# A change to a kernel

A Trainium2 kernel in raw Bass for eight cores. Each change is traced through the code before it is run; then its result is given, and at the end why.

## The inputs

From the reference program:

~~~python
kernel_name = 'mk_flamingo_gated_d1_seqx_r2_fdb9d1'
~~~

The reference program's inputs, by name, type and shape, before any split over the cores:

~~~text
x: float32 [2, 1024, 2048]
ctx_4096: float32 [2, 2048, 2048]
g_xattn: float32 [1]
g_ffn: float32 [1]
L0_xattn_x1_scale: float32 [1]
L0_xattn_x1_zp: float32 [1]
L0_xattn_x2_scale: float32 [1]
L0_xattn_x2_zp: float32 [1]
L0_ffn_qweight: int32 [8, 2048, 64]
L0_ffn_lut4: float32 [2048, 16]
L0_ffn_lut8: float32 [2048, 256]
L0_ffn_bias: float32 [2048]
~~~

## The kernel

This version passes the check below. Parts that the changes do not touch are left out, as marked.

~~~python
import numpy as np
import concourse.bass as bass
from concourse import mybir
from contextlib import ExitStack
F32 = mybir.dt.float32
F16 = mybir.dt.float16
I32 = mybir.dt.int32
I16 = mybir.dt.int16
U8 = mybir.dt.uint8
ALU = mybir.AluOpType
ACT = mybir.ActivationFunctionType
AX = mybir.AxisListType
P = 128
CORES, B, S, D = 8, 2, 1024, 2048
TOK = 512
COLS = 1024
NT = TOK // P
KT = D // P
NC = 512
CH = D // NC
KP = 4
PIECES = KT // KP
OT = COLS // P
UNITS = 2 * OT
UI = D // 2
HALVES = 2 * NT
ROWS = 4
BANKS = 4
FILL = 4
WORDS = D // 32
LEVELS = 16
LEAVES = LEVELS // 2
SELECTS = LEAVES - 1
LAST = UNITS - 1
BATCHES = OT // 2
EPS = 1e-5
MID = 128.0
BIT0_AFTER = (1, 5, 9)
PAIRS = ((0, 1), (2, 3))
Q1_BANKS = (2, 3, 4, 5, 2, 5, 3, 5)
ORDER = ([(0, t) for t in range(NT)] + [(1, t) for t in range(NT)] + [(c, t) for pair in PAIRS for c in (2, 3) for t in pair])
ROWS_AFTER = {(5, 3): (0, 1), (5, 4): (2, 3), (6, 5): (4, 5), (6, 6): (6, 7)}
Y_BANKS = 2
AHEAD = 3
PAIRED = 4
TOP = 1024.0
TOP_WORD = float(np.array([0x64006400], np.int32).view(np.float32)[0])
QUAD = 32
FILL_AFTER = {9: 8, 12: 9, 15: 10, 18: 11, 20: 12, 24: 13, 26: 14, 28: 15}
SUBTRACT_AFTER = {8: 7} | {half + 1: m for half, m in FILL_AFTER.items() if m != UNITS - 1}
SQUARES = tuple((t, part) for pair in PAIRS for part in range(2) for t in pair)
X1_AFTER = {0: (0, 1), 2: (2, 3), 3: (4, 5), 5: (6, 7)}
X1_OUT_AFTER = {5: (0, 1), 6: (2, 3), 7: (4, 5), 8: (6, 7)}
EARLY = 12
Y_AFTER = {6: 0, 7: 1, 9: 2, 10: 3, 12: 4, 13: 5}
NSCALE = 1024.0
BITS = 0x01010101
LEAF_ORDER = ((0, 0), (1, 1), (3, 2), (2, 3), (5, 4), (7, 5), (6, 6), (4, 7))
def act_leaves(n):
    return (0, 3) if n >= 9 else (0,) if n == 0 else ()
def pool_leaves(n):
    return [i for i, _ in LEAF_ORDER if i not in act_leaves(n)]
def act_made(n, i):
    return sum(len(act_leaves(m)) for m in range(n)) + act_leaves(n)[::-1].index(i) + 1
def pool_made(n, i):
    return sum(len(pool_leaves(m)) for m in range(n)) + pool_leaves(n).index(i) + 1
class Count:
    def __init__(self):
        self.n = 0
    def tick(self):
        self.n += 1
        return self.n
def build(nc, x, ctx, par6, qplanes, lut4, bias, out):
    es = ExitStack()
    with es:
        def sb(name, shape, dt):
            return es.enter_context(nc.sbuf_tensor(name, shape, dt))
        def pb(name, shape, dt):
            return es.enter_context(nc.psum_tensor(name, shape, dt))
        def sem(name):
            return es.enter_context(nc.semaphore(name))
# ... lines 82 to 113 left out
        ident32 = sb("ident32", [P, P], F32)
        negative = sb("negative", [P, P], F16)
# ... lines 116 to 128 left out
        NEG_VAR, ROOT, HALF, GAIN = range(4)
        off = sb("off", [P, NT], F32)
        INV, ERR, RSTD, MEAN_R, SQ_EPS, SUM = range(6)
# ... lines 132 to 140 left out
        tp = pb("tp", [P, 2, NC], F32)
# ... lines 142 to 162 left out
        w_full, w_hi, w_rest, w_out = sem("w_full"), sem("w_hi"), sem("w_rest"), sem("w_out")
# ... lines 164 to 169 left out
        b0_ready, masks_made = sem("b0_ready"), sem("masks_made")
        act_leaf_made, pool_leaf_made, selected = sem("act_leaf_made"), sem("pool_leaf_made"), sem("selected")
        f_done, y_scaled, y_ready, y_last = sem("f_done"), sem("y_scaled"), sem("y_ready"), sem("y_last")
        out_done = [sem("out_done0"), sem("out_done1")]
        def select_parts(n):
            return (slice(0, UI // 2), slice(UI // 2, UI)) if n == LAST else (slice(0, UI),)
        def w_blocks(n, v, e):
            k = 8 * (n % 2)
            return wT(n // 2)[:, k + v.start:k + v.stop, e]
        def w_banks(v):
            return tp[:, :, :].rearrange("p v (k m) -> p (v k) m", m=P)[:, v]
        def first_leaf(n):
            return leaf[:, 0] if n % AHEAD == 0 else leaf0[:, n % AHEAD - 1]
        def wT(o):
            return wT_lower[:, o] if o < OT // 2 else wT_upper[:, o - OT // 2]
        def nth(c, t):
            return ORDER.index((c, t)) + 1
        def bank(c, t):
            return acc[:, t] if c < 2 else acc[:, 2 * (c - 2) + t % 2]
        def q1_bank(n):
            v = Q1_BANKS[n]
            return acc_half[:, v] if v < BANKS else tp_half[:, v - BANKS]
        def n_banks(n):
            pair = tp[:, :, :] if n % 2 else acc[:, 2 * (n // ROWS):2 * (n // ROWS) + 2]
            return pair.rearrange("p v (s m) -> p (v s) m", m=P)
        def row_slot(n):
            return rown[:, n % 2 if n < ROWS else n % ROWS]
        def n_part(n, e, s=slice(0, 8)):
            t, u = n // 2, n % 2
            return nT[:, :, e, t * P:(t + 1) * P].rearrange("p (s u) m -> p u s m", u=2)[:, u, s]
        def b0_bytes(n):
            o, h = n // 2, n % 2
            v = b0[:, (o // 2) % 2, o % 2, 4 * h:4 * h + 4].rearrange("p s w -> p (s w)")
            return v.bitcast(U8)
        block = es.enter_context(nc.Block())
        @block.sync
        def _(sp):
            sp.dma_start(par[:, :], par6.partition_broadcast(P)).then_inc(par_in, 16)
            sp.dma_start(lut[:, :, :], lut4.rearrange("(t p) v -> p t v", p=P)).then_inc(lut_in, 16)
            def load_planes(g):
                sp.dma_start(qw[:, g % 2].rearrange("p t b w -> p t (b w)"), q_v[:, 2 * g:2 * g + 2]).then_inc(qw_in[g % 2], 16)
            def load_ctx(c, j):
                if c:
                    sp.wait_ge(ctx_scaled, PIECES * (c - 1) + j + 1)
                sp.dma_start(ctx_st[:, j], ctx_v[:, j * KP:(j + 1) * KP, c * NC:(c + 1) * NC]).then_inc(ctx_in[j], 16)
            load_planes(0)
            for t in range(NT):
                sp.dma_start(xs[:, t], x_v[t]).then_inc(x_in[t], 16)
                if t == 1:
                    load_ctx(0, 0)
            for j in range(1, PIECES):
                load_ctx(0, j)
            sp.dma_start(bia[:, :], bias.rearrange("(t p) -> p t", p=P), allow_slow_non_contiguous=True).then_inc(bias_in, 16)
            load_planes(1)
            for c in range(1, CH):
                for j in range(PIECES):
                    load_ctx(c, j)
            for g in range(2, BATCHES):
                sp.wait_ge(masks_made, 4 * (g - 1))
                sp.wait_ge(b0_ready, g - 1)
                load_planes(g)
            for o in range(OT):
                if o < len(Y_AFTER):
                    sp.wait_ge(y_ready, o + 1)
                else:
                    sp.wait_ge(y_last, o - len(Y_AFTER) + 1)
                sp.dma_start(out[o * P:(o + 1) * P, :], o_st[:, o % 2]).then_inc(out_done[o % 2], 16)
            for s in range(2):
                sp.wait_ge(out_done[s], 16 * (OT // 2))
        @block.gpsimd
        def _(pool):
            G = nc.gpsimd
            pool.memset(byte_bits[:, 0:1], BITS).then_inc(bits_set, 1)
            pool.memset(top[:, :], TOP_WORD).then_inc(top_ready, 1)
            for s in (2, 3):
                pool.memset(top_slots[:, s], TOP_WORD).then_inc(rows_topped, 1)
            pool.memset(ones[:, :], 1.0).then_inc(ones_ready, 1)
            pool.memset(ident[:, :], 0.0).then_inc(ident_zero, 1)
            pool.memset(ident32[:, :], 0.0).then_inc(ident_zero, 1)
            pool.memset(negative[:, :], 0.0).then_inc(ident_zero, 1)
            pool.wait_ge(ident_zero, 3)
            for eye, one in ((ident, 1.0), (ident32, 1.0), (negative, -1.0)):
                pool.affine_select(out=eye[:, :], in_=eye[:, :], compare_op=ALU.not_equal, fill=one, base=0,
                                   pattern=[[-1, P]], channel_multiplier=1).then_inc(ident_ready, 1)
            def leaf_made(n, i):
                freed = dict(LEAF_ORDER)[i]
                if i == 0:
                    if n >= AHEAD:
                        pool.wait_ge(w_full, 2 * (n - AHEAD) + 2)
                elif n:
                    pool.wait_ge(selected, SELECTS * (n - 1) + freed)
                G.tensor_scalar(leaf[:, i] if i else first_leaf(n), b0_bytes(n), lutd[:, n // 2, i:i + 1],
                                lut[:, n // 2, 2 * i:2 * i + 1], ALU.mult, ALU.add).then_inc(pool_leaf_made, 1)
            def leaves(n):
                pool.wait_ge(b0_ready, n // 4 + 1)
                for a, i in enumerate(pool_leaves(n)):
                    leaf_made(n, i)
                    if (n, a) == (1, 0):
                        scale(NT - 1)
                    for m in ROWS_AFTER.get((n, a), ()):
                        n_rows(m)
            def scale(t):
                pool.wait_ge(ln_ready, 3)
                for h in range(2):
                    v = slice(h * UI, (h + 1) * UI)
                    if h:
                        pool.wait_ge(row_clipped, h)
                    G.tensor_scalar(rounded, xs[:, t, v], lq[:, 0, t:t + 1], lq[:, 1, t:t + 1], ALU.mult, ALU.add).then_inc(row_rounded, 1)
                    pool.wait_ge(row_rounded, h + 1)
                    G.tensor_scalar(rowq_bytes[:, t, v, 0], rounded, 255.0, 0.0, ALU.min, ALU.max).then_inc(row_clipped, 1)
            def n_rows(n):
                t, u = n // 2, n % 2
                pool.wait_ge(ln_ready, 4 + t // 2)
                if n < ROWS:
                    pool.wait_ge(a_done, nth(CH - 1, 1))
                    if n >= 2:
                        pool.wait_ge(n_full, n - 1)
                else:
                    pool.wait_ge(a_done, len(ORDER))
                    pool.wait_ge(n_full, ROWS)
                G.tensor_scalar(row_slot(n), xs[:, t, u * UI:(u + 1) * UI], lnx[:, 0, t:t + 1], lnx[:, 1, t:t + 1],
                                ALU.mult, ALU.add).then_inc(n_scaled, 1)
            def out_add(o):
                pool.wait_ge(y_scaled, o + 1)
                pool.wait_ge(x1_out, o + 1)
                G.tensor_tensor(o_st[:, o % 2], o_st[:, o % 2], x1T[:, o // 2, o % 2], ALU.add).then_inc(y_ready, 1)
            def zero_points():
                pool.wait_ge(der_ready, 1)
                pool.wait_ge(ones_ready, 1)
                G.tensor_scalar(c1m[:, 0], ones[:, 0:P], der[:, C1:C1 + 1], 0.0, ALU.mult, ALU.add).then_inc(cm_hi, 1)
                G.tensor_scalar(cz[:, :], ones[:, :], der[:, CZP:CZP + 1], 0.0, ALU.mult, ALU.add).then_inc(cz_ready, 1)
                pool.wait_ge(cm_hi, 1)
                G.tensor_scalar(c1m[:, 1], c1m[:, 0], -1.0, der[:, C1:C1 + 1], ALU.mult, ALU.add).then_inc(cm_ready, 1)
            pool.wait_ge(lut_ready, 1)
            leaves(0)
            zero_points()
            for n in range(1, UNITS):
                if n - 3 in Y_AFTER:
                    out_add(Y_AFTER[n - 3])
                leaves(n)
            out_add(Y_AFTER[LAST - 2])
        @block.scalar
        def _(act):
            A = nc.scalar
            def root(n, t):
                act.wait_ge(var_ready, n if n < 4 else 2 * n - 3)
                A.activation(ln[:, ROOT, t], ln[:, NEG_VAR, t], ACT.Sqrt, scale=-1.0).then_inc(root_ready, 1)
            def leaves(n):
                if n >= UNITS:
                    return
                act.wait_ge(b0_ready, n // 4 + 1)
                for i in act_leaves(n)[::-1]:
                    if i == 0 and n >= AHEAD:
                        act.wait_ge(w_full, 2 * (n - AHEAD) + 2)
                    if i:
                        act.wait_ge(selected, SELECTS * (n - 1) + dict(LEAF_ORDER)[i])
                    A.activation(first_leaf(n) if i == 0 else leaf[:, i], b0_bytes(n), ACT.Identity,
                                 bias=lut[:, n // 2, 2 * i:2 * i + 1], scale=lutd[:, n // 2, i:i + 1]).then_inc(act_leaf_made, 1)
            def top_slot(s):
                act.wait_ge(top_ready, 1)
                A.activation(top_slots[:, s], top[:, 0:1].broadcast_to([P, 2048]), ACT.Copy).then_inc(slots_topped, 1)
            def scale(t):
                if t == 0:
                    act.wait_ge(rows_topped, 2)
                act.wait_ge(ln_ready, min(t, 2) + 1)
                A.activation(rowq_bytes[:, t, :, 0], xs[:, t], ACT.Relu, bias=lq[:, 1, t:t + 1],
                             scale=lq[:, 0, t:t + 1]).then_inc(row_scaled, 1)
            def q1_copy(n):
                t, h = n // 2, n % 2
                act.wait_ge(q1_full, n + 1)
                A.activation(q1T[:, t, 8 * h:8 * h + 8].rearrange("p k m -> p (k m)"), q1_bank(n), ACT.Copy,
                             bias=-(MID + TOP)).then_inc(q1_out, 1)
            def r_high():
                act.wait_ge(r_full, 2)
                A.activation(r_hl[:, :], tp[:, 0], ACT.Identity, bias=der[:, KC1:KC1 + 1]).then_inc(r_hi, 1)
            def r_low():
                act.wait_ge(r_rest, 1)
                low = slice(2 * QUAD, P)
                A.activation(r_hl[low, :], tp[low, 0], ACT.Identity, bias=der[low, KC1:KC1 + 1]).then_inc(r_lo, 1)
            def ctx_scale(c, j):
                act.wait_ge(ctx_in[j], 16 * (c + 1))
                if c == 0:
                    act.wait_ge(slots_topped, 2)
                if c == 1:
                    act.wait_ge(q1_full, HALVES)
                if c >= 2:
                    act.wait_ge(a_done, NT * (c - 1))
                A.activation(q2_bytes[:, c % 2, j * KP:(j + 1) * KP, :, 0], ctx_st[:, j], ACT.Relu, bias=par[:, Z2:Z2 + 1],
                             scale=der[:, RS2:RS2 + 1]).then_inc(ctx_scaled, 1)
            def x1_square(t, part):
                act.wait_ge(shift_ready, 3)
                act.wait_ge(x1_added, nth(CH - 1 if part else CH - 2, t))
                v = slice((CH - 1) * NC, D) if part else slice(0, (CH - 1) * NC)
                if t or part:
                    act.wait_ge(x1_squared, SQUARES.index((t, part)))
                A.activation(unread[:, v], xs[:, t, v], ACT.Square, bias=shift[:, t:t + 1],
                             accum_out=squares[:, part, t:t + 1]).then_inc(x1_squared, 1)
            def w_high(n, v=slice(0, 8)):
                act.wait_ge(w_full, 2 * n + v.stop // 4)
                A.activation(w_blocks(n, v, 0), w_banks(v), ACT.Copy).then_inc(w_hi, (v.stop - v.start) // 4)
            def w_low(n, v=slice(0, 8)):
                act.wait_ge(w_rest, 2 * n + v.stop // 4)
                A.activation(w_blocks(n, v, 1), w_banks(v), ACT.Copy).then_inc(w_out, (v.stop - v.start) // 4)
            def unit_step(n):
                if PAIRED + 1 < n <= EARLY:
                    w_low(n - 1)
                w_high(n)
                if n >= EARLY:
                    w_low(n)
                leaves(n + 2)
                for o in X1_OUT_AFTER.get(n, ()):
                    x1_copy(o)
                if n in Y_AFTER:
                    y_scale(Y_AFTER[n])
            def y_scale(o):
                act.wait_ge(f_done, o + 1)
                if o >= 2:
                    act.wait_ge(out_done[o % 2], 16 * (o // 2))
                A.activation(o_st[:, o % 2], acc[:, o % Y_BANKS], ACT.Copy, scale=ro[:, 0, o:o + 1]).then_inc(y_scaled, 1)
            def x1_copy(o):
                act.wait_ge(x1_full, o + 1)
                A.activation(x1T[:, o // 2, o % 2], acc[:, Y_BANKS + o % 2], ACT.Identity, bias=ro[:, 1, o:o + 1]).then_inc(x1_out, 1)
            def n_high(n):
                act.wait_ge(n_full, n + 1)
                A.activation(n_part(n, 0), n_banks(n), ACT.Copy).then_inc(n_hi, 1)
            def n_low(n):
                act.wait_ge(n_rest, n + 1)
                A.activation(n_part(n, 1), n_banks(n), ACT.Copy).then_inc(n_lo, 1)
            top_slot(0)
            act.wait_ge(par_in, 16)
            A.activation(der[:, TX:TX + 2], par[:, 4:6], ACT.Tanh).then_inc(tanh_ready, 1)
            top_slot(1)
            act.wait_ge(lut_ready, 1)
            leaves(0)
            root(1, slice(0, 1))
# ... lines 405 to 449 left out
            x1_square(3, 0)
            n_high(0)
            n_high(1)
            n_low(0)
            n_low(1)
            n_high(2)
            n_high(3)
            n_low(2)
            n_low(3)
            x1_square(2, 1)
            x1_square(3, 1)
            root(5, slice(2, 4))
            w_high(4)
            w_low(4)
            n_high(4)
            n_high(5)
            n_low(4)
            n_low(5)
            n_high(6)
            n_high(7)
            n_low(6)
            n_low(7)
            act.wait_ge(bias_in, 16)
            for n in range(PAIRED + 1, LAST - 1):
                unit_step(n)
            w_high(LAST - 1)
            w_low(LAST - 1)
            for v in (slice(0, 4), slice(4, 8)):
                w_high(LAST, v)
                w_low(LAST, v)
        @block.vector
        def _(dve):
            V = nc.vector
            own = Count()
            def after(v):
                dve.wait_ge(dve_done, v)
            def step(inst):
                inst.then_inc(dve_done, 1)
                return own.tick()
            def col(i):
                return der[:, i:i + 1]
            dve.wait_ge(bits_set, 1)
            for n in range(8):
                a = step(V.tensor_scalar(bit_of[:, n:n + 1], byte_bits[:, 0:1], n, None, ALU.logical_shift_left))
            after(a)
            dve.wait_ge(par_in, 16)
# ... lines 496 to 504 left out
            after(a)
            V.tensor_scalar(flag[:, :], col(CC1), 0.0, None, ALU.is_gt).then_inc(flag_ready, 1)
            for q in range(4):
                rows = slice(q * QUAD, (q + 1) * QUAD)
# ... lines 509 to 528 left out
            def tanh_used():
                dve.wait_ge(tanh_ready, 1)
                after(step(V.tensor_scalar(col(TFN), col(TF), 1.0 / NSCALE, None, ALU.mult)))
                a = step(V.tensor_scalar(ro[:, 0], rmax[:, 3], col(TFN), None, ALU.mult))
                after(a)
                V.tensor_tensor(col(ALPHA), col(SS), col(TX), ALU.mult).then_inc(der_ready, 1)
# ... lines 535 to 547 left out
            def unit(n):
                o, h = n // 2, n % 2
                if n:
                    dve.wait_ge(selected, SELECTS * n)
                words = qw[:, (o // 2) % 2, o % 2:o % 2 + 1, 1:4].rearrange("p a b w -> p b a w").broadcast_to([P, 3, 4, WORDS])
                bits = bit_of[:, 4 * h:4 * h + 4].rearrange("p (a s c) -> p a s c", a=1, c=1).broadcast_to([P, 3, 4, WORDS])
                V.tensor_tensor(mk_words[:, :, :, :], words, bits, ALU.bitwise_and).then_inc(masks_made, 1)
                dve.wait_ge(masks_made, n + 1)
                yield
                L = [first_leaf(n), *(leaf[:, i] for i in range(1, LEAVES))]
                for v, part in enumerate(select_parts(n)):
                    yield from tree(n, L, part, SELECTS * (n + v))
            def tree(n, L, part, before):
                def made(i):
                    if i in act_leaves(n):
                        dve.wait_ge(act_leaf_made, act_made(n, i))
                    else:
                        dve.wait_ge(pool_leaf_made, pool_made(n, i))
                def choose(dst, bit, src, fresh=(), results=0):
                    for i in fresh:
                        made(i)
                    if results:
                        dve.wait_ge(selected, before + results)
                    V.copy_predicated(L[dst][:, part], mk_bytes[:, bit - 1, part], L[src][:, part]).then_inc(selected, 1)
                choose(0, 1, 1, fresh=(0, 1))
                yield
                choose(2, 1, 3, fresh=(2, 3))
                yield
                choose(0, 2, 2, results=2)
                yield
                choose(4, 1, 5, fresh=(4, 5))
                yield
                choose(6, 1, 7, fresh=(6, 7))
                yield
                choose(4, 2, 6, results=5)
                yield
                choose(0, 3, 4, results=6)
                yield
            def some(steps):
                for _ in range(steps):
                    next(selects)
            def units():
                for n in range(UNITS):
                    yield from unit(n)
                    if n in BIT0_AFTER:
                        bit0(1 + BIT0_AFTER.index(n))
            def x_stats(t):
                dve.wait_ge(x_in[t], 16)
                for j in range(4):
                    a = step(V.bn_stats(st1[:, t, j], xs[:, t, j * NC:(j + 1) * NC]))
                after(a)
                step(V.bn_aggr(mv1[:, t], st1[:, t].rearrange("p a n -> p (a n)")))
            def root_of(n, t, between=lambda: None):
                between()
                dve.wait_ge(root_ready, n)
                after(step(V.reciprocal(lnp[:, INV, t], ln[:, ROOT, t])))
                after(step(V.tensor_tensor(ln[:, HALF, t], ln[:, NEG_VAR, t], lnp[:, INV, t], ALU.mult)))
                after(step(V.tensor_tensor(lnp[:, ERR, t], ln[:, HALF, t], lnp[:, INV, t], ALU.mult)))
                after(step(V.tensor_scalar(ln[:, GAIN, t], lnp[:, ERR, t], 0.5, 1.5, ALU.mult, ALU.add)))
                after(step(V.tensor_tensor(lnp[:, RSTD, t], ln[:, GAIN, t], lnp[:, INV, t], ALU.mult)))
            def normal_q1(n, t, between=lambda: None):
                after(own.n)
                V.tensor_scalar(ln[:, NEG_VAR, t], mv1[:, t, 1], -1.0, -EPS, ALU.mult, ALU.add).then_inc(var_ready, 1)
                V.tensor_scalar(shift[:, t], mv1[:, t, 0], -1.0, None, ALU.mult).then_inc(shift_ready, 1)
                dve.wait_ge(shift_ready, n)
                root_of(n, t, between)
                step(V.tensor_scalar(lq[:, 0, t], lnp[:, RSTD, t], col(RS1), None, ALU.mult))
                after(step(V.tensor_tensor(lnp[:, MEAN_R, t], shift[:, t], lnp[:, RSTD, t], ALU.mult)))
                V.tensor_scalar(lq[:, 1, t], lnp[:, MEAN_R, t], col(RS1), par[:, Z1:Z1 + 1], ALU.mult, ALU.add).then_inc(ln_ready, 1)
            def x1_add(c, t):
                dve.wait_ge(a_done, nth(c, t))
                v = xs[:, t, c * NC:(c + 1) * NC]
                V.scalar_tensor_tensor(v, bank(c, t), col(ALPHA), v, ALU.mult, ALU.add,
                                       accum_out=sums[:, t, c:c + 1]).then_inc(x1_added, 1)
            def x1_chunk(c, tiles=range(NT)):
                for t in tiles:
                    x1_add(c, t)
            def mean_n(pair):
                t = slice(pair[0], pair[-1] + 1)
                dve.wait_ge(x1_added, nth(CH - 1, pair[-1]))
                after(step(V.tensor_reduce(lnp[:, SUM, t], sums[:, t, :], AX.X, ALU.add)))
                step(V.tensor_scalar(mean2[:, t], lnp[:, SUM, t], 1.0 / D, None, ALU.mult))
                step(V.scalar_tensor_tensor(off[:, t], lnp[:, SUM, t], 1.0 / D, shift[:, t], ALU.mult, ALU.add))
                dve.wait_ge(x1_squared, SQUARES.index((pair[-1], 0)) + 1)
                step(V.tensor_scalar(square_rest[:, t], squares[:, 0, t], 1.0 / D, EPS, ALU.mult, ALU.add))
            def normal_n(n, pair, between):
                t = slice(pair[0], pair[-1] + 1)
                dve.wait_ge(x1_squared, SQUARES.index((pair[-1], 1)) + 1)
                after(own.n)
                after(step(V.scalar_tensor_tensor(lnp[:, SQ_EPS, t], squares[:, 1, t], 1.0 / D, square_rest[:, t], ALU.mult, ALU.add)))
                for m in pair:
                    V.scalar_tensor_tensor(ln[:, NEG_VAR, m:m + 1], off[:, m:m + 1], off[:, m:m + 1], lnp[:, SQ_EPS, m:m + 1],
                                           ALU.mult, ALU.subtract).then_inc(var_ready, 1)
                dve.wait_ge(var_ready, 2 * n - 3)
                root_of(n, t, between)
                step(V.tensor_scalar(lnx[:, 0, t], lnp[:, RSTD, t], NSCALE, None, ALU.mult))
                after(step(V.tensor_tensor(lnp[:, MEAN_R, t], mean2[:, t], lnp[:, RSTD, t], ALU.mult)))
                V.tensor_scalar(lnx[:, 1, t], lnp[:, MEAN_R, t], -NSCALE, None, ALU.mult).then_inc(ln_ready, 1)
            selects = units()
            bit0(0)
# ... lines 648 to 660 left out
            dve.wait_ge(bias_in, 16)
            step(V.tensor_scalar(ro[:, 1], bia[:, :], col(TF), None, ALU.mult))
            some(5)
            x1_chunk(1, PAIRS[1])
            some(4)
            x1_chunk(2, PAIRS[0])
            some(8)
            x1_chunk(3, PAIRS[0])
            mean_n(PAIRS[0])
            some(1)
            normal_n(4, PAIRS[0], lambda: some(1))
            x1_chunk(2, PAIRS[1])
            some(6)
            x1_chunk(3, PAIRS[1])
            mean_n(PAIRS[1])
            some(3)
            normal_n(5, PAIRS[1], lambda: some(1))
            for _ in selects:
                pass
            for o in range(len(Y_AFTER), OT):
                dve.wait_ge(f_done, o + 1)
                dve.wait_ge(x1_out, o + 1)
                dve.wait_ge(out_done[o % 2], 16 * (o // 2))
                V.scalar_tensor_tensor(o_st[:, o % 2], acc[:, o % Y_BANKS], ro[:, 0, o:o + 1], x1T[:, o // 2, o % 2],
                                       ALU.mult, ALU.add).then_inc(y_last, 1)
        @block.tensor
        def _(pe):
            T = nc.tensor
            def q1_fill(n):
                if n < HALVES - 2:
                    pe.wait_ge(row_scaled, n // 2 + 1)
                else:
                    pe.wait_ge(row_clipped, n - HALVES + 3)
                if n >= 4:
                    pe.wait_ge(q1_out, n - 1 - Q1_BANKS[n - 1::-1].index(Q1_BANKS[n]) + 1)
                for k in range(KT // 2):
                    last = T.transpose(q1_bank(n)[:, k * P:(k + 1) * P], rowq[:, n, k * P:(k + 1) * P], ident[:, :])
                last.then_inc(q1_full, 1)
            def row_sums(pair):
                pe.wait_ge(q1_out, 2 * pair[-1] + 2)
                m = slice(pair[0] * P, (pair[-1] + 1) * P)
                for k in range(KT):
                    last = T.matmul(tp[:, 0, m], ones[:, 0:P], q1T[:, pair[0]:pair[-1] + 1, k], start=k == 0 and pair[0] == 0,
                                    stop=k == KT - 1, skip_group_check=True)
                last.then_inc(r_full, 1)
            def r_subtract():
                pe.wait_ge(r_hi, 1)
                T.matmul(tp[:, 0], negative[:, :], r_hl[:, :], start=False, stop=True, skip_group_check=True).then_inc(r_rest, 1)
            def w_fill(n, halves=range(2)):
                for v in halves:
                    pe.wait_ge(selected, SELECTS * (n + 1 + (v if n == LAST else 0)))
                    if n == 0:
                        pe.wait_ge(r_lo, 1)
                    elif n == PAIRED:
                        pe.wait_ge(n_lo, 4)
                    elif n == PAIRED + 1:
                        pe.wait_ge(n_lo, 8)
                    if n:
                        pe.wait_ge(w_out, 2 * (n - 1) + v + 1)
                    for k in range(4):
                        last = T.matmul(tp[:, v, k * P:(k + 1) * P], first_leaf(n)[:, (4 * v + k) * P:(4 * v + k + 1) * P],
                                        ident32[:, :], start=k == 0, stop=True, is_transpose=True, skip_group_check=True)
                    last.then_inc(w_full, 1)
            def w_subtract(n, halves=range(2)):
                for v in halves:
                    pe.wait_ge(w_hi, 2 * n + (v + 1 if n == LAST else 2))
                    T.matmul(tp[:, v].rearrange("p (k m) -> p k m", m=P), negative[:, :], w_blocks(n, slice(4 * v, 4 * v + 4), 0),
                             start=False, stop=True, skip_group_check=True).then_inc(w_rest, 1)
            def n_fill(n):
                pe.wait_ge(n_scaled, n + 1)
                if n == 1:
                    pe.wait_ge(w_out, 2 * PAIRED)
                elif n == 5:
                    pe.wait_ge(w_out, 2 * PAIRED + 2)
                elif n % ROWS == 0:
                    pe.wait_ge(x1_added, nth(2 + n // ROWS, 3))
                else:
                    pe.wait_ge(n_lo, n - 1)
                rows = row_slot(n).rearrange("p (t s) -> p s t", s=8)
                for i in range(2 * FILL):
                    last = T.matmul(n_banks(n)[:, i], rows[:, i], ident32[:, :], start=i % FILL == 0, stop=True,
                                    is_transpose=True, skip_group_check=True)
                last.then_inc(n_full, 1)
            def n_subtract(n):
                pe.wait_ge(n_hi, n + 1)
                for v in range(2):
                    part = slice(FILL * v, FILL * v + FILL)
                    last = T.matmul(n_banks(n)[:, part], negative[:, :], n_part(n, 0, part), start=False, stop=True, skip_group_check=True)
                last.then_inc(n_rest, 1)
            def x1_fill(o):
                side = acc[:, Y_BANKS + o % 2]
                if o >= 2:
                    pe.wait_ge(x1_out, o - 1)
                for t in range(NT):
                    last = T.transpose(side[:, t * P:(t + 1) * P], xs[:, t, o * P:(o + 1) * P], ident32[:, :])
                last.then_inc(x1_full, 1)
            def off_middle(c, tiles):
                for t in tiles:
                    for e in range(2):
                        for k in range(KT):
                            T.matmul(bank(c, t), c1m[:, e], q2[:, c % 2, k], start=False, stop=False)
            def x1_piece(c, j, tiles):
                pe.wait_ge(ctx_scaled, PIECES * c + j + 1)
                if j == 0:
                    if c == 1:
                        pe.wait_ge(x1_added, nth(0, tiles[-1]))
                    elif c and tiles[0] == 0:
                        pe.wait_ge(x1_added, nth(1, 1 + 2 * (c - 2)))
                    elif c:
                        pe.wait_ge(x1_added, nth(c, 1))
                if j == PIECES - 1:
                    if c == 0 and tiles[0] == 0:
                        pe.wait_ge(cm_ready, 1)
                        pe.wait_ge(cz_ready, 1)
                        pe.wait_ge(r_lo, 1)
                    with pe.If(off_mid > 0):
                        off_middle(c, tiles)
                    pe.end_ifs()
                for t in tiles:
                    if c == 0:
                        pe.wait_ge(q1_out, 2 * t + j // 2 + 1)
                    if j == PIECES - 1:
                        T.matmul(bank(c, t), r_hl[:, t * P:(t + 1) * P], cz[:, :], start=False, stop=False)
                    for k in range(j * KP, (j + 1) * KP):
                        last = T.matmul(bank(c, t), q1T[:, t, k], q2[:, c % 2, k], start=k == 0, stop=k == KT - 1)
                    if j == PIECES - 1:
                        last.then_inc(a_done, 1)
            def ffn_pair(n, pair):
                o, h = n // 2, n % 2
                m = slice(pair[0] * P, (pair[-1] + 1) * P)
                pe.wait_ge(n_lo, 4 if pair[0] == 0 else 8)
                pe.wait_ge(w_out, 2 * n + 2)
                for k in range(8 * h, 8 * h + 8):
                    w = wT(o)[:, k]
                    T.matmul(acc[:, o, m], w[:, 0], nT[:, k, 0, m], start=k == 0, stop=False)
                    T.matmul(acc[:, o, m], w[:, 0], nT[:, k, 1, m], start=False, stop=False)
                    last = T.matmul(acc[:, o, m], w[:, 1], nT[:, k, 0, m], start=False, stop=k == KT - 1)
                if h == 1 and pair[0]:
                    last.then_inc(f_done, 1)
            def ffn(n):
                o, h = n // 2, n % 2
                dst = acc[:, o % Y_BANKS]
                if h == 0 and o >= Y_BANKS:
                    pe.wait_ge(y_scaled, o - Y_BANKS + 1)
                for v in range(2):
                    pe.wait_ge(w_out, 2 * n + v + 1)
                    for k in range(8 * h + 4 * v, 8 * h + 4 * v + 4):
                        w = wT(o)[:, k]
                        T.matmul(dst, w[:, 0], nT[:, k, 0], start=k == 0, stop=False)
                        T.matmul(dst, w[:, 0], nT[:, k, 1], start=False, stop=False)
                        last = T.matmul(dst, w[:, 1], nT[:, k, 0], start=False, stop=k == KT - 1)
                        if n == LAST - 1 and v == 1 and k == 8 * h + 5:
                            w_subtract(LAST, (0,))
                        if 2 * n + v in SUBTRACT_AFTER and k == 8 * h + 4 * v + 1:
                            w_subtract(SUBTRACT_AFTER[2 * n + v])
                        if n == LAST and v == 0 and k == 8 * h + 1:
                            w_fill(LAST, (1,))
                    if h == 1 and v == 1:
                        last.then_inc(f_done, 1)
                    if n == LAST and v == 0:
                        w_subtract(LAST, (1,))
                    if 2 * n + v in FILL_AFTER:
                        m = FILL_AFTER[2 * n + v]
                        w_fill(m, (0,) if m == LAST else range(2))
            pe.wait_ge(ident_ready, 3)
            pe.wait_ge(flag_ready, 1)
            off_mid = pe.value_load(flag[0:1, 0:1], min_val=0, max_val=1)
            p0, p1 = PAIRS
            for n in range(4):
                q1_fill(n)
            x1_piece(0, 0, p0)
            row_sums(p0)
            q1_fill(4)
            q1_fill(5)
            q1_fill(6)
            x1_piece(0, 1, p0)
            q1_fill(7)
            x1_piece(0, 0, p1)
            x1_piece(0, 1, p1)
            row_sums(p1)
# ... lines 841 to 862 left out
            x1_piece(2, 0, p1)
            x1_piece(2, 1, p1)
            x1_piece(3, 2, p0)
            x1_piece(3, 3, p0)
            w_subtract(2)
            x1_piece(2, 2, p1)
            x1_piece(2, 3, p1)
            w_fill(3)
            x1_piece(3, 0, p1)
            w_subtract(3)
            x1_piece(3, 1, p1)
            n_fill(0)
            x1_piece(3, 2, p1)
            n_fill(1)
            n_subtract(0)
            x1_piece(3, 3, p1)
            n_fill(2)
            n_subtract(1)
            n_fill(3)
            n_subtract(2)
            n_subtract(3)
            ffn_pair(0, p0)
            w_fill(4)
            ffn_pair(1, p0)
            w_subtract(4)
            ffn_pair(2, p0)
            n_fill(4)
            ffn_pair(3, p0)
            n_fill(5)
            n_subtract(4)
            n_fill(6)
            n_subtract(5)
            n_fill(7)
            n_subtract(6)
            n_subtract(7)
            for n in range(PAIRED):
                ffn_pair(n, p1)
                if n % 2 == 0:
                    w_fill(5 + n // 2)
                else:
                    w_subtract(5 + n // 2)
                for o in X1_AFTER.get(n, ()):
                    x1_fill(o)
            w_fill(7)
            for n in range(PAIRED, UNITS):
                ffn(n)
                for o in X1_AFTER.get(n, ()):
                    x1_fill(o)
def declare_and_build(nc):
    def given(name, shape, dt=F32):
        return nc.dram_tensor(name, shape, dt, kind="ExternalInput").ap()
    x = given("x", (TOK, D))
    ctx = given("ctx", (D, D))
    par6 = given("par6", (6,))
    planes = given("planes", (COLS, 4, WORDS), I32)
    lut4 = given("lut4", (COLS, LEVELS))
    bias = given("bias", (COLS,))
    out = nc.dram_tensor("out", (COLS, TOK), F32, kind="ExternalOutput").ap()
    build(nc, x, ctx, par6, planes, lut4, bias, out)
# ... lines 922 to 934 left out
        def own_first(a, axis):
            return np.roll(a, -h * (a.shape[axis] // 2), axis)
# ... lines 937 to 951 left out
~~~

## The check

Each version is built for the chip and then run in the instruction-level simulator with its race detector on. The run must end, and the outputs must be finite and agree with the reference within bounds. A version can fail by a data race, a semaphore race, a deadlock, NaN or inf, wrong values, a read of memory that it has not written, or a refusal by the build. The simulator fills memory that was never written with NaN and refuses most reads of bytes that still belong to an earlier tile.

## Change 1, to the kernel above

~~~diff
--- before.py
+++ after.py
@@ -33,6 +33,9 @@
 SELECTS = LEAVES - 1
 LAST = UNITS - 1
 BATCHES = OT // 2
+HALF_UNITS = (slice(0, 4), slice(4, 8))
+LAST_PARTS = (slice(0, 4), slice(4, 6), slice(6, 8))
+LAST_SELECTS = {4: 0, 6: SELECTS, 8: SELECTS + 1}
 EPS = 1e-5
 MID = 128.0
 BIT0_AFTER = (1, 5, 9)
@@ -46,11 +49,11 @@
 TOP = 1024.0
 TOP_WORD = float(np.array([0x64006400], np.int32).view(np.float32)[0])
 QUAD = 32
-FILL_AFTER = {9: 8, 12: 9, 15: 10, 18: 11, 20: 12, 24: 13, 26: 14, 28: 15}
-SUBTRACT_AFTER = {8: 7} | {half + 1: m for half, m in FILL_AFTER.items() if m != UNITS - 1}
+FILL_AFTER = {8: 8, 12: 9, 15: 10, 18: 11, 22: 12, 24: 13, 26: 14, 28: 15}
+SUBTRACT_AFTER = {half + 1: m for half, m in FILL_AFTER.items() if m != UNITS - 1}
 SQUARES = tuple((t, part) for pair in PAIRS for part in range(2) for t in pair)
-X1_AFTER = {0: (0, 1), 2: (2, 3), 3: (4, 5), 5: (6, 7)}
-X1_OUT_AFTER = {5: (0, 1), 6: (2, 3), 7: (4, 5), 8: (6, 7)}
+X1_AFTER = {5: (6, 7)}
+X1_OUT_AFTER = {8: (6, 7)}
 EARLY = 12
 Y_AFTER = {6: 0, 7: 1, 9: 2, 10: 3, 12: 4, 13: 5}
 NSCALE = 1024.0
@@ -255,7 +258,7 @@
                 freed = dict(LEAF_ORDER)[i]
                 if i == 0:
                     if n >= AHEAD:
-                        pool.wait_ge(w_full, 2 * (n - AHEAD) + 2)
+                        pool.wait_ge(w_full, 4 * (n - AHEAD) + 4)
                 elif n:
                     pool.wait_ge(selected, SELECTS * (n - 1) + freed)
                 G.tensor_scalar(leaf[:, i] if i else first_leaf(n), b0_bytes(n), lutd[:, n // 2, i:i + 1],
@@ -320,7 +323,7 @@
                 act.wait_ge(b0_ready, n // 4 + 1)
                 for i in act_leaves(n)[::-1]:
                     if i == 0 and n >= AHEAD:
-                        act.wait_ge(w_full, 2 * (n - AHEAD) + 2)
+                        act.wait_ge(w_full, 4 * (n - AHEAD) + 4)
                     if i:
                         act.wait_ge(selected, SELECTS * (n - 1) + dict(LEAF_ORDER)[i])
                     A.activation(first_leaf(n) if i == 0 else leaf[:, i], b0_bytes(n), ACT.Identity,
@@ -365,13 +368,13 @@
                 A.activation(unread[:, v], xs[:, t, v], ACT.Square, bias=shift[:, t:t + 1],
                              accum_out=squares[:, part, t:t + 1]).then_inc(x1_squared, 1)
             def w_high(n, v=slice(0, 8)):
-                act.wait_ge(w_full, 2 * n + v.stop // 4)
-                A.activation(w_blocks(n, v, 0), w_banks(v), ACT.Copy).then_inc(w_hi, (v.stop - v.start) // 4)
+                act.wait_ge(w_full, 4 * n + v.stop // 2)
+                A.activation(w_blocks(n, v, 0), w_banks(v), ACT.Copy).then_inc(w_hi, (v.stop - v.start) // 2)
             def w_low(n, v=slice(0, 8)):
-                act.wait_ge(w_rest, 2 * n + v.stop // 4)
-                A.activation(w_blocks(n, v, 1), w_banks(v), ACT.Copy).then_inc(w_out, (v.stop - v.start) // 4)
+                act.wait_ge(w_rest, 4 * n + v.stop // 2)
+                A.activation(w_blocks(n, v, 1), w_banks(v), ACT.Copy).then_inc(w_out, (v.stop - v.start) // 2)
             def unit_step(n):
-                if PAIRED + 1 < n <= EARLY:
+                if 2 * PAIRED < n <= EARLY:
                     w_low(n - 1)
                 w_high(n)
                 if n >= EARLY:
@@ -462,21 +465,39 @@
             w_high(4)
             w_low(4)
             n_high(4)
+            w_high(5)
+            w_low(5)
+            n_low(4)
             n_high(5)
-            n_low(4)
+            n_high(6)
             n_low(5)
-            n_high(6)
+            n_low(6)
             n_high(7)
-            n_low(6)
             n_low(7)
             act.wait_ge(bias_in, 16)
-            for n in range(PAIRED + 1, LAST - 1):
+            w_high(6)
+            w_low(6)
+            x1_copy(0)
+            x1_copy(1)
+            y_scale(0)
+            w_high(7)
+            leaves(9)
+            w_low(7)
+            x1_copy(2)
+            x1_copy(3)
+            y_scale(1)
+            x1_copy(4)
+            x1_copy(5)
+            for n in range(2 * PAIRED, LAST - 1):
                 unit_step(n)
             w_high(LAST - 1)
             w_low(LAST - 1)
-            for v in (slice(0, 4), slice(4, 8)):
-                w_high(LAST, v)
-                w_low(LAST, v)
+            w_high(LAST, LAST_PARTS[0])
+            w_low(LAST, LAST_PARTS[0])
+            w_high(LAST, LAST_PARTS[1])
+            w_high(LAST, LAST_PARTS[2])
+            w_low(LAST, LAST_PARTS[1])
+            w_low(LAST, LAST_PARTS[2])
         @block.vector
         def _(dve):
             V = nc.vector
@@ -563,7 +584,7 @@
                         dve.wait_ge(act_leaf_made, act_made(n, i))
                     else:
                         dve.wait_ge(pool_leaf_made, pool_made(n, i))
-                def choose(dst, bit, src, fresh=(), results=0):
+                def choose(dst, bit, src, fresh=(), results=0, part=part):
                     for i in fresh:
                         made(i)
                     if results:
@@ -581,7 +602,12 @@
                 yield
                 choose(4, 2, 6, results=5)
                 yield
-                choose(0, 3, 4, results=6)
+                if n == LAST and part.start:
+                    middle = (part.start + part.stop) // 2
+                    choose(0, 3, 4, results=6, part=slice(part.start, middle))
+                    choose(0, 3, 4, results=6, part=slice(middle, part.stop))
+                else:
+                    choose(0, 3, 4, results=6)
                 yield
             def some(steps):
                 for _ in range(steps):
@@ -673,8 +699,8 @@
             some(6)
             x1_chunk(3, PAIRS[1])
             mean_n(PAIRS[1])
-            some(3)
-            normal_n(5, PAIRS[1], lambda: some(1))
+            some(5)
+            normal_n(5, PAIRS[1], lambda: None)
             for _ in selects:
                 pass
             for o in range(len(Y_AFTER), OT):
@@ -706,32 +732,32 @@
             def r_subtract():
                 pe.wait_ge(r_hi, 1)
                 T.matmul(tp[:, 0], negative[:, :], r_hl[:, :], start=False, stop=True, skip_group_check=True).then_inc(r_rest, 1)
-            def w_fill(n, halves=range(2)):
-                for v in halves:
-                    pe.wait_ge(selected, SELECTS * (n + 1 + (v if n == LAST else 0)))
+            def w_fill(n, parts=HALF_UNITS):
+                for v in parts:
+                    pe.wait_ge(selected, SELECTS * (n + 1) + (LAST_SELECTS[v.stop] if n == LAST else 0))
                     if n == 0:
                         pe.wait_ge(r_lo, 1)
                     elif n == PAIRED:
                         pe.wait_ge(n_lo, 4)
-                    elif n == PAIRED + 1:
+                    elif n == PAIRED + 2:
                         pe.wait_ge(n_lo, 8)
                     if n:
-                        pe.wait_ge(w_out, 2 * (n - 1) + v + 1)
-                    for k in range(4):
-                        last = T.matmul(tp[:, v, k * P:(k + 1) * P], first_leaf(n)[:, (4 * v + k) * P:(4 * v + k + 1) * P],
-                                        ident32[:, :], start=k == 0, stop=True, is_transpose=True, skip_group_check=True)
-                    last.then_inc(w_full, 1)
-            def w_subtract(n, halves=range(2)):
-                for v in halves:
-                    pe.wait_ge(w_hi, 2 * n + (v + 1 if n == LAST else 2))
-                    T.matmul(tp[:, v].rearrange("p (k m) -> p k m", m=P), negative[:, :], w_blocks(n, slice(4 * v, 4 * v + 4), 0),
-                             start=False, stop=True, skip_group_check=True).then_inc(w_rest, 1)
+                        pe.wait_ge(w_out, 4 * (n - 1) + v.stop // 2)
+                    for k in range(v.start, v.stop):
+                        last = T.matmul(tp[:, k // 4, k % 4 * P:(k % 4 + 1) * P], first_leaf(n)[:, k * P:(k + 1) * P],
+                                        ident32[:, :], start=k % 4 == 0, stop=True, is_transpose=True, skip_group_check=True)
+                    last.then_inc(w_full, (v.stop - v.start) // 2)
+            def w_subtract(n, parts=HALF_UNITS):
+                for v in parts:
+                    pe.wait_ge(w_hi, 4 * n + (v.stop // 2 if n == LAST else 4))
+                    T.matmul(w_banks(v), negative[:, :], w_blocks(n, v, 0),
+                             start=False, stop=True, skip_group_check=True).then_inc(w_rest, (v.stop - v.start) // 2)
             def n_fill(n):
                 pe.wait_ge(n_scaled, n + 1)
                 if n == 1:
-                    pe.wait_ge(w_out, 2 * PAIRED)
+                    pe.wait_ge(w_out, 4 * PAIRED)
                 elif n == 5:
-                    pe.wait_ge(w_out, 2 * PAIRED + 2)
+                    pe.wait_ge(w_out, 4 * PAIRED + 8)
                 elif n % ROWS == 0:
                     pe.wait_ge(x1_added, nth(2 + n // ROWS, 3))
                 else:
@@ -789,7 +815,7 @@
                 o, h = n // 2, n % 2
                 m = slice(pair[0] * P, (pair[-1] + 1) * P)
                 pe.wait_ge(n_lo, 4 if pair[0] == 0 else 8)
-                pe.wait_ge(w_out, 2 * n + 2)
+                pe.wait_ge(w_out, 4 * n + 4)
                 for k in range(8 * h, 8 * h + 8):
                     w = wT(o)[:, k]
                     T.matmul(acc[:, o, m], w[:, 0], nT[:, k, 0, m], start=k == 0, stop=False)
@@ -803,25 +829,28 @@
                 if h == 0 and o >= Y_BANKS:
                     pe.wait_ge(y_scaled, o - Y_BANKS + 1)
                 for v in range(2):
-                    pe.wait_ge(w_out, 2 * n + v + 1)
+                    pe.wait_ge(w_out, 4 * n + (3 if n == LAST and v else 2 * v + 2))
                     for k in range(8 * h + 4 * v, 8 * h + 4 * v + 4):
+                        if n == LAST and k == 8 * h + 6:
+                            pe.wait_ge(w_out, 4 * n + 4)
                         w = wT(o)[:, k]
                         T.matmul(dst, w[:, 0], nT[:, k, 0], start=k == 0, stop=False)
                         T.matmul(dst, w[:, 0], nT[:, k, 1], start=False, stop=False)
                         last = T.matmul(dst, w[:, 1], nT[:, k, 0], start=False, stop=k == KT - 1)
                         if n == LAST - 1 and v == 1 and k == 8 * h + 5:
-                            w_subtract(LAST, (0,))
+                            w_subtract(LAST, LAST_PARTS[:1])
                         if 2 * n + v in SUBTRACT_AFTER and k == 8 * h + 4 * v + 1:
                             w_subtract(SUBTRACT_AFTER[2 * n + v])
-                        if n == LAST and v == 0 and k == 8 * h + 1:
-                            w_fill(LAST, (1,))
+                        if n == LAST and k == 8 * h + 2:
+                            w_fill(LAST, LAST_PARTS[1:2])
                     if h == 1 and v == 1:
                         last.then_inc(f_done, 1)
                     if n == LAST and v == 0:
-                        w_subtract(LAST, (1,))
+                        w_fill(LAST, LAST_PARTS[2:])
+                        w_subtract(LAST, LAST_PARTS[1:])
                     if 2 * n + v in FILL_AFTER:
                         m = FILL_AFTER[2 * n + v]
-                        w_fill(m, (0,) if m == LAST else range(2))
+                        w_fill(m, LAST_PARTS[:1] if m == LAST else HALF_UNITS)
             pe.wait_ge(ident_ready, 3)
             pe.wait_ge(flag_ready, 1)
             off_mid = pe.value_load(flag[0:1, 0:1], min_val=0, max_val=1)
@@ -875,9 +904,10 @@
             x1_piece(3, 2, p1)
             n_fill(1)
             n_subtract(0)
-            x1_piece(3, 3, p1)
+            x1_piece(3, 3, p1[:1])
+            n_subtract(1)
             n_fill(2)
-            n_subtract(1)
+            x1_piece(3, 3, p1[1:])
             n_fill(3)
             n_subtract(2)
             n_subtract(3)
@@ -887,23 +917,30 @@
             w_subtract(4)
             ffn_pair(2, p0)
             n_fill(4)
+            w_fill(5)
             ffn_pair(3, p0)
+            w_subtract(5)
+            n_subtract(4)
             n_fill(5)
-            n_subtract(4)
             n_fill(6)
             n_subtract(5)
+            n_subtract(6)
             n_fill(7)
-            n_subtract(6)
             n_subtract(7)
-            for n in range(PAIRED):
-                ffn_pair(n, p1)
-                if n % 2 == 0:
-                    w_fill(5 + n // 2)
-                else:
-                    w_subtract(5 + n // 2)
-                for o in X1_AFTER.get(n, ()):
-                    x1_fill(o)
+            w_fill(6)
+            ffn_pair(0, p1)
+            w_subtract(6)
+            x1_fill(0)
+            x1_fill(1)
+            ffn_pair(1, p1)
             w_fill(7)
+            ffn_pair(2, p1)
+            w_subtract(7)
+            x1_fill(2)
+            x1_fill(3)
+            ffn_pair(3, p1)
+            x1_fill(4)
+            x1_fill(5)
             for n in range(PAIRED, UNITS):
                 ffn(n)
                 for o in X1_AFTER.get(n, ()):
~~~

### Trace

1. Hunks in order.
- Constants: HALF_UNITS, LAST_PARTS (0:4, 4:6, 6:8), LAST_SELECTS {4:0, 6:7, 8:8}. FILL_AFTER, SUBTRACT_AFTER, X1_AFTER and X1_OUT_AFTER are re-keyed.
- Pool and ACT leaf waits on `w_full` go from 2 to 4 per unit.
- `w_high`/`w_low`: `w_full`, `w_hi`, `w_rest`, `w_out` count 4 per unit, one per two blocks.
- ACT order is rewritten around units 5 to 7, and unit 15 goes in three parts.
- `tree`: the last choose of unit 15 is split in two.
- DVE: `some(5)` and an empty `between` before root 5.
- PE: `w_fill`, `w_subtract`, `n_fill`, `ffn_pair`, `ffn` are recounted, and the fill order is rewritten. Banks: tp 0 and 1, acc 0 to 3.

2. Counters. An ordinary unit fills 0:4 and 4:8 with `last.then_inc(w_full, (v.stop - v.start) // 2)`, 2 each, so 4n+4 after unit n. `w_high(n)` waits 4n+4 and adds 4. `w_subtract` waits `w_hi` 4n+4 and adds 2 twice. `w_low` adds 4. For n=0 the values are 4, for n=7 they are 32. Unit 15 starts at 60, and its parts give 62, 63, 64. The waits use 4·15 + stop//2 = 62, 63, 64. The consumer in `ffn` uses 62, then 63, then 64 at k=14. The counts agree.

3. Does `selected` reach LAST_SELECTS? Units 0 to 14 give 105, part 0 of unit 15 gives 112, and the second part adds 6 shared chooses (118) plus two (119, 120). The fills wait 112, 119, 120. The split at column 768 is the end of block 5. `results=6` waits 112+6=118 for both, and the two pieces write disjoint columns. This closes. DVE and PE therefore agree on which leaf columns are ready.

4. Can the new early order deadlock? PE: n_fill(4), w_fill(5), ffn_pair(3,p0), w_subtract(5), n_subtract(4). ACT: n_high(4), w_high(5), w_low(5), n_low(4), n_high(5), n_high(6), n_low(5), n_low(6), n_high(7), n_low(7). n_fill(5) waits `w_out` 24, which is unit 5's total, and reuses tp only then. n_fill(6) waits `n_lo` 5, met by n_low(4). n_fill(7) waits `n_lo` 6, met by n_low(5), which needs n_subtract(5), issued before. w_fill(6) waits `n_lo` 8, so tp is free of n part 7.

5. Units 6 and 7. ACT does x1_copy(0), x1_copy(1), y_scale(0) before w_high(7). PE issues x1_fill(0), x1_fill(1), ffn_pair(1,p1), whose `f_done` is 1, before w_fill(7). Then x1_fill(2) waits `x1_out` 1. y_scale(1) needs `f_done` 2 from ffn_pair(3,p1), which waits for nothing later. leaves(9) on ACT waits `selected` 58, and unit 8's leaf 0 waits `w_full` 24. Pool reaches out_add(0) only at n=9, and y_scale(0) is already past. No cycle.

6. Later table. Fill 8 comes after half 8, and subtract 8 inside half 9. unit_step(9) begins with w_low(8), and fill 9 at half 12 waits for it. x1_copy(6) and x1_copy(7) sit in step 8, and x1_fill(6) and x1_fill(7) follow ffn(5), which needs nothing of unit 8. Fill 12 at half 22, subtract in half 23, and ffn(12) waits `w_out` 50, supplied by w_low(12) in unit_step(12). Its y_scale(4) needs `f_done` 5, from ffn(9). No cycle.

7. Is n_fill(2) before x1_piece(3,3) of tile 3 a cycle? It needs n_rows(2), after Pool's leaf (5,4), which waits `selected` 28+4=32. DVE must reach 32 before its blocked x1_add(3,3). The step count depends on left-out DVE lines, as does the extra step in `some(5)`. Not decidable here, so no claim.

8. Accumulate bits for the split fill. `start=k % 4 == 0` is true at k=4 only. This clears bank tp 1, and blocks 5, 6, 7 find their bits clear and overwrite. The subtract of 4:6 comes after fill 6:8, which has no `start`, so neither half's bits are cleared in between. The values are right.

9. Who else is in tp bank 1 during that fill? Blocks 4 to 7 share one 2 KiB bank: 128 fp32 each, so 4:6 is bytes 0 to 1023 and 6:8 bytes 1024 to 2047, on all 128 partitions. After fill 4:6, `w_full` is 63, and ACT may run `w_high(LAST, LAST_PARTS[1])`, a read of tp bank 1. PE continues with k=11 and `w_fill(LAST, LAST_PARTS[2:])`. Its waits are `selected` 120 and `w_out` 56+4=60. Neither implies `w_hi` 63. So a PE write and an ACT read of one bank are unordered.

10. Does a later wait separate the rest? After fill 6:8, `w_full` is 64 and ACT may start `w_high(LAST, LAST_PARTS[2])`. PE's next instruction is the subtract of 4:6, waiting only `w_hi` 63. It writes tp bank 1 while ACT reads its other half. `w_hi` 64 guards only the subtract of 6:8. That subtract in turn is unordered with `w_low(LAST, LAST_PARTS[1])`, released by `w_rest` 63. There are three unordered pairs in all. The Trainium skill's PSUM page states that two engines on one bank and quadrant at once collide even at disjoint columns, and says to guard by bank.

11. Did the earlier code have this overlap? Its parts 0:4 and 4:8 lay in tp 0 and tp 1, separate banks. `w_high` of a whole unit waits for both halves, and `w_subtract` waits for that whole copy. The sharing is new with LAST_PARTS.

12. Weighing. Counts, selections and accumulate bits hold, and the printed order shows no cycle. The conflict in tp bank 1 in unit 15 has no ordering wait. The pair in step 10 is released by the same fill and tends to overlap in time. The doubt is whether the detector judges by bank or by bytes, since the bytes are disjoint, plus the unseen DVE step count. The forecast is a PSUM bank conflict.

Verdict before the run: it fails with a data race (chance of passing: 23 in 100).

### Result

The version failed with a data race.

~~~text
PsumBankConflict: PSUM bank conflict (core 0): Activation READ(tp) and the earlier PE WRITE(tp) both use PSUM bank 5, partitions 0-31, and nothing orders them: the earlier instruction is PE instruction #1108 and engine Activation is only synchronized with PE instructions through #1103.
Prior Instruction I-3272 :  PE Matmult out=[dt.float32@tp_set+896:[[1024, 128], [1, 128]]] in=[dt.float32@ident32_set:[[128, 128], [1, 128]], dt.float32@leaf_set+896:[[8192, 128], [1, 128]]] start_tensor_calc=False stop_tensor_calc=True is_transpose=True tile_size=(128, 128) tile_position=(0, 0)  update:S[w_full]++1
Current Instruction I-721 : ACT Activation wait:S[w_full]>=63 out=[dt.float16@area_set+31744:[[32768, 128], [256, 2], [1, 128]]] in=[dt.float32@tp_set+512:[[1024, 128], [1, 256]], 0, 1, 0] func=ActivationFunctionType.Copy  update:S[w_hi]++1
~~~

## Trying a fix

Step 9 found it: PE #1108 is the last transpose of fill 6:8 (tp+896), while the ACT copy of part 4:6 (tp+512) waits only for `w_full` 63, met by #1103. Giving 6:8 tp bank 0, free since `w_out` 62, also removes step 10's pairs.

~~~diff
--- before.py
+++ after.py
@@ -181,5 +181,6 @@
             return wT(n // 2)[:, k + v.start:k + v.stop, e]
         def w_banks(v):
-            return tp[:, :, :].rearrange("p v (k m) -> p (v k) m", m=P)[:, v]
+            at = slice(0, 2) if v == LAST_PARTS[2] else v
+            return tp[:, :, :].rearrange("p v (k m) -> p (v k) m", m=P)[:, at]
         def first_leaf(n):
             return leaf[:, 0] if n % AHEAD == 0 else leaf0[:, n % AHEAD - 1]
@@ -745,6 +746,6 @@
                         pe.wait_ge(w_out, 4 * (n - 1) + v.stop // 2)
                     for k in range(v.start, v.stop):
-                        last = T.matmul(tp[:, k // 4, k % 4 * P:(k % 4 + 1) * P], first_leaf(n)[:, k * P:(k + 1) * P],
-                                        ident32[:, :], start=k % 4 == 0, stop=True, is_transpose=True, skip_group_check=True)
+                        last = T.matmul(w_banks(v)[:, k - v.start], first_leaf(n)[:, k * P:(k + 1) * P],
+                                        ident32[:, :], start=k == v.start, stop=True, is_transpose=True, skip_group_check=True)
                     last.then_inc(w_full, (v.stop - v.start) // 2)
             def w_subtract(n, parts=HALF_UNITS):
~~~

`ffn(LAST)` passes `w_out` 62 before fill 6:8, so the last read of tp bank 0 is over. The fill sets `start` at block 6 and clears only that bank; the subtracts and copies follow through `w_banks`. No count changes and no wait is added, so no new cycle arises. The remaining risk is a second fault in the last few instructions, since the run had reached unit 15 before stopping. Chance of passing: 88 in 100.

The patched version passed the check.

The run confirms that separate banks for the parts of unit 15 remove the reported conflict, and that no other fault the check can see is left in the patched version; the patched version was not run on a chip. The patch cures the fault. It adds no wait and keeps the three parts and their overlap of PE with ACT. The run did not test the two hunks separately, but they belong together: the fill hunk places the transposes through `w_banks`, and the copies and subtracts of the part already find them there.

## Why change 1 failed

The deciding rule is in the Trainium skill's PSUM page: order is needed per bank and quadrant, even for disjoint columns. Before the change the two parts of unit 15 lay in different banks of `tp`, and for every other unit one copy waited for both fills and both subtracts waited for that copy.

A chip would be exposed (not run): by that page an overlap raises `PSUM_COLLISION` and the colliding reads mostly return wrong data.

The trace in hindsight. The forecast was right. Step 9 decided it and named the pair that the message reports; step 10 added further pairs and step 11 explained why whole halves had been safe. One remark in step 5 is not supported: that `y_scale(0)` is already past when Pool reaches `out_add(0)`. The leaves of unit 8 only put Pool behind `selected` 56 and `w_full` 24, so Pool may have to wait there for `y_scaled` 1. There is still no cycle, because `y_scale(0)` needs nothing that Pool issues later. Step 12 is also loose where it says that the pair in step 10 is released by the same fill: the fill of 6:8 releases only ACT's copy of 6:8, while the subtract of 4:6 waits for `w_hi` 63, from the copy of 4:6. The two are unordered all the same.

The message settles the doubt of step 12: the detector judges by bank, not by bytes. Step 7 left a possible cycle open because DVE lines are left out; the patched version, with the same order, completes, so none exists in the simulator. The further pairs of step 10 were not reported; the patched version puts the two parts in different banks, so it has none of them.

To carry over. When a change splits a PSUM fill, copy and subtract pipeline into parts smaller than a bank, list which parts share a bank and check that every PE write there is ordered, before or after, against each access of another engine to a neighbouring part in the same bank and quadrant, even where the columns are disjoint.
